# A change to a kernel

A Trainium2 kernel in raw Bass. Each change is traced through the code before it is run; then its result is given, and at the end why.

## The inputs

From the reference program:

~~~python
kernel_name = 'mk_hybrid_d2_jaxref_r8_87a45f'
~~~

The reference program's inputs, by name, type and shape:

~~~text
L0_attn_a_x: float32 [4, 1024, 128]
L0_attn_a_ln_g: float32 [128]
L0_attn_a_ln_b: float32 [128]
L0_attn_a_w_qkv: float32 [128, 384]
L0_attn_a_b_qkv: float32 [384]
L0_attn_a_w_rel: float32 [8, 16]
L0_attn_a_w_out: float32 [128, 128]
L0_attn_a_b_out: float32 [128]
L0_attn_b_rms_w: float32 [128]
L0_attn_b_in_W: float32 [128, 512]
L0_attn_b_in_b: float32 [512]
L0_attn_b_conv_w: float32 [256, 4]
L0_attn_b_conv_b: float32 [256]
L0_attn_b_A_log: float32 [256, 16]
L0_attn_b_dbc_W: float32 [256, 48]
L0_attn_b_dbc_b: float32 [48]
L0_attn_b_dup_W: float32 [16, 256]
L0_attn_b_dup_b: float32 [256]
L0_attn_b_out_W: float32 [256, 128]
L0_attn_b_out_b: float32 [128]
L0_ffn_router_w: float32 [8, 128]
L0_ffn_w13: float32 [8, 128, 512]
L0_ffn_w2: float32 [8, 256, 128]
L1_attn_a_Wq: float32 [128, 128]
L1_attn_a_bq: float32 [128]
L1_attn_a_Wk: float32 [128, 128]
L1_attn_a_bk: float32 [128]
L1_attn_a_Wv: float32 [128, 128]
L1_attn_a_bv: float32 [128]
L1_attn_a_Wg: float32 [128, 3]
L1_attn_a_bg: float32 [3]
L1_attn_a_Wo: float32 [128, 128]
L1_attn_a_bo: float32 [128]
L1_attn_b_q_proj_w: float32 [128, 128]
L1_attn_b_k_proj_w: float32 [128, 128]
L1_attn_b_v_proj_w: float32 [128, 128]
L1_attn_b_b_proj_w: float32 [4, 128]
L1_attn_b_q_conv_w: float32 [128, 4]
L1_attn_b_k_conv_w: float32 [128, 4]
L1_attn_b_v_conv_w: float32 [128, 4]
L1_attn_b_fir_w3: float32 [128, 3]
L1_attn_b_fir_w7: float32 [128, 7]
L1_attn_b_fir_w15: float32 [128, 15]
L1_attn_b_fir_w31: float32 [128, 31]
L1_attn_b_gate_w1: float32 [256, 152]
L1_attn_b_gate_b1: float32 [256]
L1_attn_b_gate_w2: float32 [24, 256]
L1_attn_b_gate_b2: float32 [24]
L1_attn_b_gate_log_temp: float32 [4]
L1_attn_b_alpha_stat: float32 [6]
L1_attn_b_o_norm_w: float32 [32]
L1_attn_b_o_proj_w: float32 [128, 128]
L1_ffn_w1_w: float32 [512, 128]
L1_ffn_w1_s: float32 [512]
L1_ffn_w2_w: float32 [512, 128]
L1_ffn_w2_s: float32 [512]
L1_ffn_h1_w: float32 [512, 512]
L1_ffn_h1_s: float32 [512]
L1_ffn_h2_w: float32 [512, 512]
L1_ffn_h2_s: float32 [512]
L1_ffn_w3_w: float32 [128, 512]
L1_ffn_w3_s: float32 [128]
~~~

## The kernel

This version passes the check below. Parts that the changes do not touch are left out, as marked.

~~~python
from collections import Counter, defaultdict
from contextlib import ExitStack
import itertools
import math
import numpy as np
import concourse.bass as bass
from concourse import mybir
F32 = mybir.dt.float32
BF16 = mybir.dt.bfloat16
F16 = mybir.dt.float16
U32 = mybir.dt.uint32
ALU = mybir.AluOpType
# ... lines 13 to 15 left out
B, T, D = 4, 1024, 128
TILES = B * T // P
TPB = T // P
BANK = 512
# ... lines 20 to 33 left out
    def at(self, n):
        return self.sem, self.base + n
# ... lines 36 to 71 left out
        self.engine, self.ended = engine, signal
# ... lines 73 to 78 left out
        self.before = [None] * len(slots)
    def take(self, by):
        at = self.n % len(self.slots)
        self.n += 1
        self.over[by] += 1
        earlier, self.before[at] = self.before[at], (by, self.over[by])
# ... lines 85 to 94 left out
        self.n, self.before = Counter(), {}
# ... lines 96 to 106 left out
        for piece, after in zip(chain, chain[1:]):
# ... lines 108 to 157 left out
        engine = names.split()[0]
# ... lines 159 to 183 left out
class Norm:
# ... lines 185 to 188 left out
        self.moments = sbuf("ln_moments", [P, TILES, 2])
# ... lines 190 to 232 left out
    def apply(self, dve, b, rescaled=False):
        x, inv, moments, settle = self.net.residual, self.inv, self.moments, Settled(dve, self.step)
# ... lines 235 to 262 left out
    def root(self, act, b):
# ... lines 264 to 279 left out
    def scalar_turned(self, act):
        for c in range(CHUNKS):
            act.wait_ge(*self.turned.at(c + 1))
# ... lines 283 to 290 left out
    def tensor(self, pe):
        for c in range(CHUNKS):
            if c >= len(self.ring):
                pe.wait_ge(*self.featured.at(c + 1 - len(self.ring)))
            self.turn(pe, c, self.ring[c % len(self.ring)]).then_inc(*self.turned.one())
# ... lines 296 to 301 left out
HEADS = 16
HD = D // HEADS
# ... lines 304 to 317 left out
def attention_stage(nc, net):
    with ExitStack() as stack:
# ... lines 320 to 340 left out
        given = ((gain, "a_gain"), (w_rel, "a_rel"), (bias_qk, "a_bqk"), (w_qkv, "a_qkv"), (w_out, "a_out"),
                 (bias_v, "a_bv"), (bias_out, "a_bout"), (select, "head_select"))
# ... lines 343 to 346 left out
        values = sbuf("values", [P, 2, TPB, HEADS, HD + 1])
# ... lines 348 to 357 left out
        sums = sbuf("sums", [P, GROUPS, T])
# ... lines 359 to 483 left out
        with nc.Block() as block:
            @block.sync
            def _(sp):
                net.load_first(sp)
                for buffer, name in given:
                    source = dram[name].rearrange("o d -> d o") if buffer is bias_v else dram[name]
                    sp.dma_start(buffer[:], source).then_inc(*loads.dma())
# ... lines 491 to 538 left out
                def below_sums(b, half):
                    sp.wait_ge(*summed.at(HALVES * GROUPS * (b + 1) - 1 + half))
                    for h in range(GROUP):
                        at = 32 * h + HD
                        sp.dma_start(den_dram[half, 0, :, h, :].unsqueeze(0),
                                     sums[at:at + 1, :, half_of(half)]).then_inc(*below_out.dma())
# ... lines 545 to 602 left out
            def _(pe):
# ... lines 604 to 608 left out
                def prepare(b, i):
                    use = one("prepare", b, i)
                    pe.wait_ge(*loads.at(16 * len(given)))
# ... lines 612 to 616 left out
                    else:
                        for j in range(TPC):
                            cols = use.slot[:, j * P:(j + 1) * P]
                            token = b * T + (TPC * (i - 4) + j) * P
# ... lines 621 to 669 left out
                def weigh(g, half, k):
# ... lines 671 to 676 left out
                    for h in range(GROUP):
                        made = pe.matmul(out_acc[32 * h:32 * h + HD + 1, :],
                                         values[:, b % 2, k, first + h, :],
# ... lines 680 to 682 left out
                def normalise(b, half):
# ... lines 684 to 686 left out
                    for what in range(2 if (b, half) == direct else 1):
                        for group in range(GROUPS):
                            made = pe.matmul(use.slot[32 * group:32 * (group + 1), what, :], select[:, what, :],
                                             sums[:, group, half_of(half)], start=True, stop=True)
# ... lines 691 to 705 left out
            def _(act):
                act.wait_ge(*begun.at(1))
                def root(b):
                    norm.root(act, b)
                def turn(b):
                    if b == 0:
                        act.wait_ge(*loads.at(16 * len(given)))
# ... lines 713 to 717 left out
                def prepare(b, i):
# ... lines 719 to 726 left out
                    else:
# ... lines 728 to 730 left out
                        act.copy(values[:, b % 2, TPC * (i - 4):TPC * (i - 3), :, 0:HD],
# ... lines 732 to 750 left out
                def weigh(g, half, k):
                    if k == TPB - 1:
# ... lines 753 to 755 left out
                        act.copy(sums[:, g % GROUPS, half_of(half)], out_acc).then_inc(*summed.one())
                pieces = {"moments": root, "turn": turn, "prepare": prepare, "bias_row": copy_bias, "turn_peaks": turn_peaks, "exp": exp,
# ... lines 758 to 762 left out
            def _(dve):
                settle = Settled(dve, step)
                norm.begin(dve)
                dve.memset(values[:, :, :, :, HD], 1.0)
# ... lines 767 to 771 left out
                def normalise_input(b):
                    norm.apply(dve, b)
                def make_phi():
                    dve.wait_ge(*table_in.at(16))
                    dve.wait_ge(*loads.at(16 * len(given)))
# ... lines 777 to 817 left out
                pieces = {"moments": take_moments, "norm": normalise_input, "phi": make_phi, "score": score, "peaks": peaks,
# ... lines 819 to 823 left out
EXPERTS, HIDDEN_E = 8, 256
EB = HIDDEN_E // P
def moe_stage(nc, net, name):
    with ExitStack() as stack:
# ... lines 828 to 842 left out
        hidden = sbuf("hidden", [P, 3, EB, 2, BANK], F16)
# ... lines 844 to 854 left out
        turned = net.signals("turned_even turned_odd")
# ... lines 856 to 859 left out
        loads = ((0, 1), (1, 2), (2, 4), (4, EXPERTS))
        weights_in = net.signals("w_first_in w_second_in w_third_in w_rest_in")
        load_of = lambda e_: next(n for n, (_, end) in enumerate(loads) if e_ < end)
        def ahead(j):
# ... lines 864 to 869 left out
            if b < B:
                yield from {0: [("moments", b, 0)], 1: [("moments", b, 1)], 2: [("root", b)], 3: [("apply", b, 0)],
                            4: [("apply", b, 1)], 5: [("turn", b, 0)], 6: [("turn", b, 1)],
                            7: [("logits", b), ("raise", b)], 8: [("choose", b, 0)],
                            9: [("choose", b, 1), ("choose", b, 2)]}.get(at, ())
        def schedule():
            yield "moments", 0, 0
            yield "moments", 0, 1
            yield "root", 0
            for half in range(HALVES):
                yield "apply", 0, half
# ... lines 881 to 909 left out
        with nc.Block() as block:
            @block.sync
            def _(sp):
                w13_in = net.dram["w13"].rearrange("e d i -> d e i")
                w2_in = net.dram["w2"].rearrange("e (k i) d -> i e k d", i=P)
                for n, (first, end) in enumerate(loads):
# ... lines 916 to 919 left out
            def _(pe):
                def turn(b, half):
                    use = uses["turn", b, half]
                    wait_empty(pe, use, (gate_empty, value_empty)[half])
                    norm.turn(pe, HALVES * b + half, use.slot).then_inc(*turned[half].one())
# ... lines 925 to 949 left out
                def down(j):
                    hs, out, e_ = hidden[:, j % 3], outs[j % 2], j % EXPERTS
# ... lines 952 to 965 left out
            def _(act):
                def split(e_):
                    first, end = loads[load_of(e_)]
# ... lines 969 to 975 left out
                def turn(b, half):
                    c = HALVES * b + half
                    act.wait_ge(*turned[half].at(b + 1))
# ... lines 979 to 992 left out
                def keep(j, k):
# ... lines 994 to 997 left out
                    act.activation(hidden[:, j % 3, k, 0, :], exact_sb[:, i % 3, :],
                                   ACT.Copy).then_inc(*hidden_high.one())
                pieces = {"root": lambda b: norm.root(act, b), "ready": make_ready, "split": split, "turn": turn, "raise": raise_,
# ... lines 1001 to 1005 left out
            def _(pool):
                for i in range(EB * units):
                    pool.wait_ge(*hidden_high.at(i + 1))
                    low = hidden[:, i // EB % 3, i % EB, 1, :]
                    if i // EB >= 3:
                        pool.wait_ge(*out_full.at(i // EB - 2))
                    pool.tensor_tensor(low, exact_sb[:, i % 3, :], hidden[:, i // EB % 3, i % EB, 0, :],
                                       ALU.subtract).then_inc(*hidden_low.one())
            @block.vector
            def _(dve):
# ... lines 1016 to 1078 left out
                pieces = {"moments": lambda b, half: norm.take_half_moments(dve, b, half),
                          "apply": lambda b, half: norm.apply_half(dve, b, half), "turn": turn, "split": split,
# ... lines 1081 to 1093 left out
MAMBA_COST = {
    "moments": [("dve", 2.6)], "norm_root": [("act", 0.4)], "rescale": [("dve", 0.7), ("act", 0.4)], "apply": [("dve", 4.1)],
    "features": [("pe", 1.7), ("act", 1.2)], "bias": [("pool port", 5.0)],
    "fill": [("pe", 2.3), ("act", 2.4), ("dve", 3.9)], "gate": [("pe", 2.3), ("act", 1.1)], "silu": [("act", 2.0)],
# ... lines 1098 to 1102 left out
MAMBA_TABLE = {"norm_root": "sqrt", "rescale": "sqrt", "gate": "silu", "silu": "silu", "softplus": "ln", "decay": "exp"}
MAMBA_FILLED_BY = {"decay": "rates", "scan": "inputs"}
def mamba_order():
# ... lines 1106 to 1109 left out
    for b in range(B):
        chains.append([(what, b) for what in ("moments", "norm_root", "rescale", "apply", "features")])
        chains.append([("bias", b)])
        chains.append([("fill", b, m) for m in range(CB)] + [("silu", b)]
# ... lines 1114 to 1119 left out
        needs["bias", b] += [("apply", b)]
        needs["fill", b, 0] += [("features", b)]
        needs["gate", b, 0] += [("features", b)]
        needs["bc", b, 2, 0] += [("gate", b, CB - 1)]
        needs["softplus", b, 0] += [("bc", b, 0, 1)]
        if b:
            rest = "rest" if b > 1 else "first_rest"
            needs["moments", b] += [("features", b - 1)]
            needs["apply", b] += [("bias", b - 1)]
            needs["features", b] += [("fill", b - 1, CB - 1), ("gate", b - 1, CB - 1)]
# ... lines 1130 to 1161 left out
    sums = []
    for b, m, sub in groups:
        sums += [("sum", b, m, sub, half) for half in range(HALVES)]
        needs["sum", b, m, sub, 0] += [("product", b, m, sub, 3)]
        if sub == SUBS - 1:
            sums.append(("gated", b, m))
            needs["gated", b, m] += [("gate", b, m)]
    chains.append(sums)
# ... lines 1170 to 1173 left out
    def frees(piece):
        return None if piece[0] in MAMBA_FILLED_BY.values() else (MAMBA_FILLED_BY.get(piece[0], piece[0]),) + piece[1:]
    return planned(chains, needs, MAMBA_COST, 0.008, {}, MAMBA_TABLE, banks_for, frees)
def mamba_stage(nc, net):
    with ExitStack() as stack_of:
        def sbuf(what, shape, dtype=F32):
            return stack_of.enter_context(nc.sbuf_tensor("mamba_" + what, shape, dtype))
        given = {}
# ... lines 1182 to 1216 left out
        pair = lambda i: ps[:, i:i + 2, :].rearrange("p a t -> p (a t)")
# ... lines 1218 to 1235 left out
        emptied_by = {"features": "act", "fill": "dve", "gate": "act", "bc": "act", "softplus": "dve", "rates": "act",
                      "inputs": "scan", "project": "dve"}
        so_far, emptied_with = Counter(), {}
        for engine in ("act", "dve"):
# ... lines 1240 to 1253 left out
        with nc.Block() as block:
# ... lines 1255 to 1269 left out
            def _(pe):
# ... lines 1271 to 1279 left out
                def features(b):
                    use = steps["features", b]
# ... lines 1282 to 1285 left out
                def fill(b, m):
                    use = steps["fill", b, m]
                    wait_empty(use)
                    pe.wait_ge(*steps_act.at(steps["features", b].over))
# ... lines 1290 to 1338 left out
                pieces = {"features": features, "fill": fill, "gate": gate_, "bc": bc, "softplus": softplus,
# ... lines 1340 to 1344 left out
            def _(act):
# ... lines 1346 to 1352 left out
                def features(b):
                    use = steps["features", b]
# ... lines 1355 to 1376 left out
                def silu(b):
# ... lines 1378 to 1422 left out
                pieces = {"norm_root": lambda b: norm.root(act, b), "rescale": lambda b: norm.second_root(act, b),
                          "features": features, "fill": fill, "gate": gate_, "silu": silu, "bc": bc, "softplus": softplus,
# ... lines 1425 to 1466 left out
            def _(dve):
                settle = Settled(dve, dve_step)
                norm.begin(dve).then_inc(*begun.one())
                def moments(b):
                    norm.take_moments(dve, b)
                def apply(b):
                    if b:
                        dve.wait_ge(*biased.at(b))
                        dve.wait_ge(*steps_full.at(steps["features", b - 1].n))
                    norm.apply(dve, b, rescaled=True)
# ... lines 1477 to 1528 left out
                pieces = {"moments": moments, "rescale": lambda b: norm.rescale(dve, b), "apply": apply, "fill": fill,
# ... lines 1530 to 1540 left out
def sparse_stage(nc, net):
    with ExitStack() as stack:
# ... lines 1543 to 1559 left out
        given = []
# ... lines 1561 to 1584 left out
        values = sbuf("values", [P, B, TPB, HEADS, HD + 1])
        p_values = sbuf("p_values", [P, B, SELECTED // P, HEADS, HD + 1])
        xT = sbuf("xT", [P, B * T])
        sums = sbuf("sums", [P, 2, GROUPS, T])
# ... lines 1589 to 1621 left out
        powers = sums[:].rearrange("p a g (h q) -> p a h g q", h=HALVES)
# ... lines 1623 to 1629 left out
        (loads, begun, key_full, key_act, key_dve, score_full, score_dve, halved, means_made, gates_out, biased,
         block_parts_made, block_below_out, block_below_in, block_inverted, block_inverse_out, block_inverse_in,
         scored, ranked, picked_out, chosen_in, table_in, peaks_made, weighed, summed,
         below_out, last_below_out, inverted, factor_out, factor_in, blended, mixed_made, step, pool_step) = net.signals(
            "loads begun key_full key_act key_dve score_full score_dve halved means_made gates_out biased "
# ... lines 1635 to 1760 left out
        def schedule():
# ... lines 1762 to 1767 left out
            yield "moments", 0
            yield "moments", 1
# ... lines 1770 to 1782 left out
            for b in range(2, B):
                yield "moments", b
# ... lines 1785 to 1865 left out
        with nc.Block() as block:
            @block.sync
            def _(sp):
                for buffer, source in given:
                    sp.dma_start(buffer[:], source).then_inc(*loads.dma())
# ... lines 1871 to 1951 left out
                def below(b, half):
# ... lines 1953 to 1955 left out
                    for kind in range(2):
                        for h in range(GROUP):
                            at = 32 * h + HD
                            sp.dma_start(below_dram[b, half, kind, :, h, :].unsqueeze(0),
                                         sums[at:at + 1, kind, :, columns(half)]).then_inc(*below_out.dma())
# ... lines 1961 to 2003 left out
            def _(pool):
                settle = Settled(pool, pool_step)
                def bias(b):
                    if b == 0:
                        pool.wait_ge(*loads.at(16 * len(given)))
# ... lines 2009 to 2060 left out
            def _(pe):
# ... lines 2062 to 2071 left out
                def qk(b, i):
                    use = one("qk", b, i)
                    if b == i == 0:
                        pe.wait_ge(*loads.at(16 * len(given)))
# ... lines 2076 to 2253 left out
                def weigh(g, half, s):
# ... lines 2255 to 2265 left out
                    else:
                        first = TPC * half + 2 * (s - 2)
                        at = first % TPC
                        for keys, queries, count in ((first, first, 2), (first - 1, first, 1), (first + 1, first + 1, 1)):
# ... lines 2270 to 2272 left out
                            for h in range(GROUP):
                                made = pe.matmul(out_acc[32 * h:32 * h + HD + 1, to:to + count * P],
                                                 values[:, b, keys, head + h, :], w[:, h, col:col + count * P],
                                                 start=count == 2, stop=count == 1, skip_group_check=True)
                    made.then_inc(*weighed.one())
                def make_numerators(b, half):
                    for kind, use in enumerate(uses["numerators", b, half]):
                        pe.wait_ge(*summed.at(sum_no(GROUPS * (b + 1) - 1, half, kind)))
                        wait_empty(pe, use, key_empty)
                        for quad in range(GROUPS):
                            made = pe.matmul(use.slot[32 * quad:32 * (quad + 1), :], select[:, 0, :],
                                             sums[:, kind, quad, columns(half)], start=True, stop=True)
# ... lines 2285 to 2304 left out
            def _(act):
# ... lines 2306 to 2309 left out
                def gate(c):
                    use = one("gate", c)
                    if c == 0:
                        act.wait_ge(*loads.at(16 * len(given)))
# ... lines 2314 to 2338 left out
                def lay(b, c):
                    use = one("lay", b, c)
                    act.wait_ge(*key_full.at(use.n))
                    act.copy(values[:, b, TPC * c:TPC * (c + 1), :, 0:HD],
# ... lines 2343 to 2388 left out
                def keep_sum(g, half, s):
# ... lines 2390 to 2397 left out
                    act.copy(sums[:, kind, quad, columns(half)], out_acc).then_inc(*summed.one())
# ... lines 2399 to 2404 left out
                def below(b, half):
# ... lines 2406 to 2408 left out
                    for kind in range(2):
                        for h in range(GROUP):
                            at = 32 * h + HD
                            act.dma_start(below_dram[b, half, kind, :, h, :].unsqueeze(0),
                                          sums[at:at + 1, kind, :, columns(half)]).then_inc(*last_below_out.dma())
                pieces = {"below": below, "moments": lambda b: norm.root(act, b), "turn": turn, "gate": gate, "qk": qk, "v": v,
# ... lines 2415 to 2421 left out
            def _(dve):
# ... lines 2423 to 2428 left out
                dve.memset(values[:, :, :, :, HD], 1.0)
                dve.memset(p_values[:, :, :, :, HD], 1.0)
                dve.memset(out_acc, 0.0).then_inc(*begun.one())
                def normalise_input(b):
                    norm.apply(dve, b)
                    if b == 0:
                        dve.wait_ge(*loads.at(16 * len(given)))
# ... lines 2436 to 2539 left out
                pieces = {"moments": lambda b: norm.take_moments(dve, b), "norm": normalise_input,
# ... lines 2541 to 2550 left out
def ffn_stage(nc, net, name):
    with ExitStack() as stack:
# ... lines 2553 to 2561 left out
        (scales_in, turned, tokens_high, tokens_low, third_scaled, weights_high, first_low, weights_low, gate_full, full,
         by_act, by_dve, high_made, low_made, pool_step) = net.signals(
            "scales_in turned tokens_high tokens_low third_scaled weights_high first_low weights_low gate_full full "
# ... lines 2565 to 2574 left out
        def ahead(step, layer):
            yield from {(1, 0): [("weights", 3), ("apply", 1, 0), ("apply", 1, 1)],
                        (1, 1): [("tokens", 2), ("tokens", 3)],
                        (2, 0): [("weights", 4)],
                        (2, 1): [("moments", 2, 0), ("moments", 2, 1)],
                        (2, 2): [("moments", 3, 0), ("moments", 3, 1), ("root", 2), ("root", 3)],
                        (3, 0): [("apply", 2, 0)], (3, 1): [("apply", 2, 1)], (3, 2): [("tokens", 4)],
                        (3, 3): [("tokens", 5)], (4, 0): [("apply", 3, 0)], (4, 1): [("apply", 3, 1)],
                        (4, 2): [("tokens", 6)], (4, 3): [("tokens", 7)]}.get((step, layer), ())
        def schedule():
            yield "moments", 0, 0
            yield "moments", 0, 1
            yield "root", 0
            yield "weights", 0
            yield "weights", 1
            yield "apply", 0, 0
            yield "apply", 0, 1
# ... lines 2592 to 2594 left out
            yield "moments", 1, 0
            yield "moments", 1, 1
            yield "root", 1
# ... lines 2598 to 2628 left out
        with nc.Block() as block:
# ... lines 2630 to 2643 left out
            def _(pe):
                def tokens(c):
                    use, = uses["tokens", c]
                    wait_empty(pe, use, empty)
                    norm.turn(pe, c, use.slot).then_inc(*turned.one())
# ... lines 2649 to 2687 left out
            def _(act):
                def tokens(c):
                    use, = uses["tokens", c]
                    act.wait_ge(*turned.at(c + 1))
# ... lines 2692 to 2732 left out
                pieces = {"root": lambda b: norm.root(act, b), "tokens": tokens, "weights": split_weights,
# ... lines 2734 to 2756 left out
            def _(dve):
# ... lines 2758 to 2800 left out
                pieces = {"moments": lambda b, half: norm.take_half_moments(dve, b, half),
                          "apply": lambda b, half: norm.apply_half(dve, b, half), "tokens": tokens, "gated": gated, "wide": wide, "last": last}
# ... lines 2803 to 2813 left out
GATED = KH * BRANCHES
GATE_WIDE = 256
GB = GATE_WIDE // P
LEVELS = 5
FLOOR = 0.05
L2_EPS, O_EPS = 1e-12, 1e-5
LONG = len(FIR_TAPS) - 1
TAP_ORDER = [(k, n) for k in range(max(FIR_TAPS)) for n, count in enumerate(FIR_TAPS) if n != LONG and k < count]
STAT_ORDER = [4, 0, 1, 2, 3, 5]
RAW_ORDER = [1, 0, 2]
PIECE_COST = {
    "moments": [("dve", 1.25)], "norm_root": [("act", 0.5)], "apply": [("dve", 1.1)], "features": [("pe", 0.8), ("act", 0.6)],
    "raw": [("pe", 3.4)], "convolve": [("act", 1.1), ("dve", 3.9)], "beta": [("pe", 3.3), ("act", 1.2)],
    "silu": [("act", 4.2)], "values": [("act", 1.1)],
    "sums": [("pe", 2.0), ("act", 0.35), ("dve", 0.95)], "spread": [("pe", 2.2)], "lengthen": [("act", 1.2)],
    "scale": [("pool port", 4.8), ("dve port", 2.7)], "temper": [("act", 4.5), ("dve", 0.7)],
    "heads": [("pe", 1.2)], "turned": [("act", 1.7)], "cross": [("pe", 1.15), ("dve", 2.4)],
    "level": [("pe", 1.05), ("dve", 0.45)], "grow": [("pe", 1.05), ("dve", 0.9)],
    "uw": [("pe", 1.9), ("act", 0.8)], "keep": [("pe", 4.2)], "kept": [("dve", 0.9), ("act", 0.45)],
    "step": [("pe", 0.33), ("dve", 0.2)], "tap": [("dve port", 1.5)], "scaled": [("act", 0.72)], "long_tap": [("pool port", 1.44)],
    "ruled": [("pe", 1.8), ("dve", 0.7)], "absolute": [("act", 0.63)], "stat": [("pe", 0.65)], "stat_end": [("act", 1.4)],
    "hidden": [("pe", 4.4), ("act", 1.4)], "logit_rows": [("pe", 1.5), ("act", 0.4)], "logits": [("pe", 0.45), ("dve", 0.9), ("act", 0.35)], "mix": [("dve", 1.4)],
# ... lines 2836 to 2844 stand in the diff
            "hidden": 2, "logit_rows": 1, "logits": 1, "sources": 2, "turn": 1, "out": 1}
SHARED = [0, 1, 2, 3, 6, 7]
TABLE = {"norm_root": "sqrt", "beta": "sigmoid", "silu": "silu", "sums": "sqrt", "hidden": "gelu", "logits": "exp", "root": "sqrt"}
def delta_chains():
    chains, needs, halves = [], defaultdict(list), [(b, half) for b in range(B) for half in range(HALVES)]
    for b in range(B):
        keeps = lambda of: [("keep", of, pair) for pair in range(PAIRS)]
        chains.append([("moments", b, 0), ("moments", b, 1), ("norm_root", b), ("apply", b, 0), ("apply", b, 1),
                       ("features", 2 * b), ("features", 2 * b + 1)])
        chains.append([("raw", b, n) for n in RAW_ORDER])
        chains.append([("convolve", b, n) for n in RAW_ORDER] + [("silu", b), ("sums", b), ("spread", b, 1), ("spread", b, 0)])
        chains.append([("lengthen", b, 1), ("lengthen", b, 0)])
        for n in RAW_ORDER:
            needs["convolve", b, n] += [("raw", b, n)]
        for n in range(2):
            needs["lengthen", b, n] += [("spread", b, n)]
        chains.append([("values", b)])
        needs["values", b] += [("silu", b)]
        chains.append([("beta", b)])
        chains.append([("scale", b)])
        needs["scale", b] += [("lengthen", b, 0), ("beta", b), ("values", b)]
        needs["raw", b, RAW_ORDER[0]] += [("features", 2 * b + 1)]
        needs["beta", b] += [("raw", b, RAW_ORDER[-1])]
        if b:
            needs["raw", b, RAW_ORDER[0]] += [("values", b - 1)]
            needs["silu", b] += [("scale", b - 1)]
            needs["moments", b, 0] += [("convolve", 0, RAW_ORDER[-1]) if b == 1 else ("features", 2 * b - 1)]
        if b >= 2:
            needs["raw", b, RAW_ORDER[0]] += keeps(b - 2)
        if b >= 3:
            needs["raw", b, RAW_ORDER[0]] += [("sources", b - 3, 1, TPC - 1)]
        for way in range(2):
            chain = []
            for pair in range(way, PAIRS, 2):
                chain += ([("cross", b, pair)]
                          + [(what, b, pair, level) for level in range(1, LEVELS) for what in ("level", "grow")]
                          + [("uw", b, pair), ("keep", b, pair)])
                chains += [[("heads", b, pair), ("turned", b, pair)], [("kept", b, pair)]]
                of_way = ("keep",) + divmod(PAIRS * b + pair - 2, PAIRS)
                needs["heads", b, pair] += [("scale", b)] + ([of_way] if b or pair > 1 else [])
                needs["uw", b, pair] += [("turned", b, pair)]
                needs["kept", b, pair] += [("keep", b, pair)]
# ... lines 2887 to 2891 left out
        needs["step", b, 0] += [("kept", b, pair) for pair in range(PAIRS)] + ([("step", b - 1, CPB - 2)] if b else [])
        taps = [("tap", b, i) for i in range(len(TAP_ORDER))]
        needs[taps[0]] += [("values", b)] + ([("sources", b - 1, 1, TPC - 1)] if b else [("features", CHUNKS - 1)])
# ... lines 2895 to 2905 left out
    chains.append([("temper",)])
    needs["temper",] += [("scale", 0)]
    for no, (b, half) in enumerate(halves):
        before = halves[no - 1] if no else None
# ... lines 2910 to 2912 left out
        needs["ruled", b, half] += [("sources", b - 1, 1, TPC - 1)] if b else [("features", CHUNKS - 1)]
        chains.append([("stat", b, half, i) for i in range(BRANCHES)]
                      + [(what, b, half) for what in ("stat_end", "hidden", "logit_rows", "logits", "mix")])
        chains.append([("absolute", b, half, i) for i in range(BRANCHES)])
        for i in range(BRANCHES):
            needs["stat", b, half, i] += [("absolute", b, half, i)]
            if no or i > 1:
                needs["absolute", b, half, i] += [("stat", b, half, i - 2) if i > 1 else ("stat",) + before + (BRANCHES - 2 + i,)]
        needs["absolute", b, half, 0] += [("values", b)] + ([("absolute",) + before + (BRANCHES - 1,)] if no else [])
        needs["absolute", b, half, 1] += [("tap", b, len(TAP_ORDER) - 1)]
        needs["absolute", b, half, 4] += [("long_tap", b, FIR_TAPS[LONG] - 1, HALVES - 1)]
        needs["absolute", b, half, 5] += [("ruled", b, half)]
        needs["logits", b, half] += [("temper",)]
        chains.append([("sources", b, half, t) for t in range(TPC)])
        for t in range(TPC):
            needs["token", b, half, t] += [("sources", b, half, t)]
        chains.append([("token", b, half, t) for t in range(TPC)]
                      + [(what, b, half) for what in ("square", "root", "o_scale", "turn", "out")])
        needs["sources", b, half, 0] += [("mix", b, half)]
        if no:
            needs[first] += [("stat_end",) + before]
            needs["stat_end", b, half] += [("logit_rows",) + before]
            needs["logit_rows", b, half] += [("logits",) + before]
            needs["sources", b, half, 0] += [("out",) + before]
    return chains, needs
def delta_order():
    chains, needs = delta_chains()
    def banks_for(piece, full, reserved):
# ... lines 2941 to 2943 left out
        if piece[0] == "raw":
# ... lines 2945 to 2951 left out
    def frees(piece):
        if piece[0] == "stat_end":
            return ("stat",) + piece[1:] + (0,)
        return None if piece[0] == "stat" or piece[0] in DELTA_FILLED_BY.values() else filled_by(piece)
    return planned(chains, needs, PIECE_COST, URGENCY, AHEAD, TABLE, banks_for, frees, ("cross", "keep"))
def delta_stage(nc, net):
    with ExitStack() as stack:
        def sbuf(what, shape, dtype=F32):
            return stack.enter_context(nc.sbuf_tensor("delta_" + what, shape, dtype))
        given = []
# ... lines 2962 to 2968 left out
        early = len(given)
# ... lines 2970 to 2999 left out
        absolute = sbuf("absolute", [P, 2, BANK])
        stats = sbuf("stats", [32, BANK])
        hidden = sbuf("hidden", [P, GB, BANK])
        logit_rows = sbuf("logit_rows", [P, P])
# ... lines 3004 to 3011 left out
        temper = sbuf("temper", [P, 2, GATED])
        eps = sbuf("eps", [P, 2])
        ps = stack.enter_context(nc.psum_tensor("delta_ps", [P, 8, BANK], F32))
        inv_temp, soft = temper[:, 0, :], temper[:, 1, :]
# ... lines 3016 to 3019 left out
        (early_loads, loads, begun, softened, tempered, gained, wide_full, wide_act, wide_dve, cross_full, cross_act, cross_dve,
         diag_full, diag_dve, first_taps, silued, squared, unit, k_scaled, q_scaled, beta_v, turned_back,
         kept_w, tapped, long_scaled, long_added, absolute_made, stat_summed, stat_act, shifted, raised, combined, squared_o, summed_o, rooted_o,
         scaled_o, step, act_step) = net.signals(
            "early_loads loads begun softened tempered gained wide_full wide_act wide_dve cross_full cross_act cross_dve "
# ... lines 3025 to 3031 left out
        by_act = {"features": 1, "beta": 2, "spread": 2, "heads": 2, "uw": 2, "sums": 1, "hidden": 2, "logit_rows": 1, "turn": 1}
        by_dve = {"raw": 1, "step": 1, "ruled": 1, "logits": 1, "sources": 2, "out": 1}
        emptied_with, so_far, kept, turns = {}, Counter(), {}, {}
        for engine, kinds in (("act", by_act), ("dve", by_dve)):
# ... lines 3036 to 3039 left out
        for engine, kinds in (("act", ("keep",)), ("dve", ("cross",)), ("dve", ("level", "grow"))):
# ... lines 3041 to 3044 left out
        for piece in order["dve"]:
            if piece[0] == "kept":
                kept[filled_by(piece)] = len(kept) + 1
# ... lines 3048 to 3051 left out
        for piece in order["pe"]:
# ... lines 3053 to 3056 left out
            if piece[0] == "raw":
# ... lines 3058 to 3071 left out
        all_kept = lambda b: max(kept[piece] for piece in keeps_of(b))
# ... lines 3073 to 3087 left out
        with nc.Block() as block:
            @block.sync
            def _(sp):
                for n, (buffer, from_dram) in enumerate(given):
                    sp.dma_start(buffer[:], from_dram).then_inc(*(early_loads if n < early else loads).dma())
# ... lines 3093 to 3115 left out
            def _(pe):
# ... lines 3117 to 3119 left out
                def features(c):
                    use = one("features", c)
# ... lines 3122 to 3127 left out
                def project_raw(b, n):
                    use = one("raw", b, n)
                    if b == 0 and n == RAW_ORDER[0]:
                        pe.wait_ge(*early_loads.at(16 * early))
                        pe.wait_ge(*begun.at(1))
                    if n == RAW_ORDER[0]:
                        pe.wait_ge(*wide_act.at(one("features", HALVES * b + 1).over))
# ... lines 3135 to 3143 left out
                def sum_squares(b):
                    use = one("sums", b)
# ... lines 3146 to 3173 left out
                def turn_heads(b, pair):
                    if b == pair == 0:
                        pe.wait_ge(*loads.at(16 * (len(given) - early)))
# ... lines 3177 to 3219 left out
                def values_and_keys(b, pair):
# ... lines 3221 to 3223 left out
                    for tile, use in enumerate(uses["uw", b, pair]):
# ... lines 3225 to 3231 left out
                def keep_products(b, pair):
                    use, kat, uw = one("keep", b, pair), kat_all[:, pair % 2], uw_all[:, pair % 2]
                    with_w, with_u = use.slot[:, :, 0], use.slot[:, :, 1]
                    pe.wait_ge(*wide_act.at(one("uw", b, pair).over))
                    pe.wait_ge(*cross_dve.at(crosses["cross", b, pair].over))
                    wait_empty(use)
                    for tile in range(2):
                        for h in range(KH):
                            out = slice(KC * h, KC * (h + 1))
                            for product_of in range(3):
                                for c in range(CPT):
                                    rows = slice(KC * c, KC * (c + 1))
                                    u, w = uw[rows, tile, h, 0, :], uw[rows, tile, h, 1, :]
# ... lines 3245 to 3277 left out
                def stat(b, half, i):
                    use, no, p = one("stat", b, half, 0), HALVES * b + half, STAT_ORDER[i]
                    if i == 0:
                        if no == 0:
                            pe.wait_ge(*loads.at(16 * (len(given) - early)))
                        wait_empty(use)
                    pe.wait_ge(*absolute_made.at(BRANCHES * no + i + 1))
                    for t in range(TPC):
                        made = pe.matmul(use.slot[32 * t:32 * (t + 1), 0:P], stat_select[:, p, :],
                                         absolute[:, i % 2, t * P:(t + 1) * P], start=i == 0, stop=i == BRANCHES - 1)
                    made.then_inc(*stat_summed.one())
                def gate_hidden(b, half):
                    for m, use in enumerate(uses["hidden", b, half]):
# ... lines 3291 to 3294 left out
                def rows_of_logits(b, half):
                    use = one("logit_rows", b, half)
                    pe.wait_ge(*wide_act.at(one("hidden", b, half).over))
                    wait_empty(use)
                    terms = [(w_logit[:, m, :], hidden[:, m, :]) for m in range(GB)] + [(w_alpha[:], stats[:])]
# ... lines 3300 to 3304 left out
                def gate_logits(b, half):
                    use = one("logits", b, half)
                    pe.wait_ge(*wide_act.at(one("logit_rows", b, half).over))
                    wait_empty(use)
                    pe.transpose(use.slot[:, 0:P], logit_rows[:], net.ident[:]).then_inc(*wide_full.one())
# ... lines 3310 to 3337 left out
                pieces = {"features": features, "raw": project_raw, "beta": project_beta, "sums": sum_squares,
                          "spread": spread_over_heads, "heads": turn_heads, "cross": cross_products,
                          "level": level_product, "grow": grow, "uw": values_and_keys, "keep": keep_products,
                          "step": state_step, "ruled": ruled, "stat": stat, "hidden": gate_hidden,
                          "logit_rows": rows_of_logits, "logits": gate_logits, "sources": sources, "turn": turn, "out": out}
# ... lines 3343 to 3346 left out
            def _(act):
                settle = Settled(act, act_step)
                act.wait_ge(*begun.at(1))
                def features(c):
                    use = one("features", c)
                    act.wait_ge(*wide_full.at(use.n))
                    norm.copy_turned(act, c, use.slot).then_inc(*wide_act.one())
                def temper_gates():
                    act.wait_ge(*loads.at(16 * (len(given) - early)))
# ... lines 3356 to 3359 left out
                def first_tap(b, n):
                    use = one("raw", b, n)
# ... lines 3362 to 3376 left out
                def silu(b):
                    outs = (q_all[:, b % 3, :], k_all[:, b % 2, :])
                    act.wait_ge(*wide_dve.at(one("raw", b, RAW_ORDER[-1]).over))
# ... lines 3380 to 3387 left out
                def values(b):
                    v = v_all[:, b % 3, HISTORY:]
                    act.activation(v, v, ACT.Silu).then_inc(*silued.one())
                def root_lengths(b):
                    use = one("sums", b)
# ... lines 3393 to 3408 left out
                def copy_uw(b, pair):
                    for tile, use in enumerate(uses["uw", b, pair]):
# ... lines 3411 to 3413 left out
                def copy_kept(b, pair):
# ... lines 3415 to 3419 left out
                    act.wait_ge(*kept_w.at(kept["keep", b, pair]))
                    act.copy(by_two(mine[:, :, 1]), use.slot[:, :, 1]).then_inc(*cross_act.one())
                def take_absolute(b, half, i):
# ... lines 3423 to 3433 left out
                    act.activation(absolute[:, i % 2, :], source(b, half, p, columns(half)),
                                   ACT.Abs).then_inc(*absolute_made.one())
                def stat_end(b, half):
                    use, no = one("stat", b, half, 0), HALVES * b + half
                    if no:
                        act.wait_ge(*wide_full.at(before_half("logit_rows", b, half).n))
# ... lines 3440 to 3444 left out
                def scaled(b, k, half):
                    at = HISTORY + k - FIR_TAPS[LONG] + 1 + half * BANK
                    tap = sum(FIR_TAPS[:LONG]) + k
                    if k == half == 0:
                        if b == 0:
                            act.wait_ge(*loads.at(16 * (len(given) - early)))
# ... lines 3451 to 3459 left out
                def gate_hidden(b, half):
                    for m, use in enumerate(uses["hidden", b, half]):
                        act.wait_ge(*wide_full.at(use.n))
                        act.activation(hidden[:, m, :], use.slot, ACT.Gelu,
                                       bias=b_gate[:, m:m + 1]).then_inc(*wide_act.one())
                def rows_of_logits(b, half):
                    use = one("logit_rows", b, half)
                    act.wait_ge(*wide_full.at(use.n))
                    act.copy(logit_rows[:], use.slot[:, 0:P]).then_inc(*wide_act.one())
# ... lines 3469 to 3475 left out
                def root(b, half):
# ... lines 3477 to 3483 left out
                pieces = {"norm_root": lambda b: norm.root(act, b), "features": features, "temper": temper_gates,
                          "convolve": first_tap, "beta": sigmoid, "silu": silu, "values": values, "sums": root_lengths, "lengthen": copy_spread, "turned": copy_turned,
                          "scaled": scaled, "uw": copy_uw, "kept": copy_kept, "absolute": take_absolute, "stat_end": stat_end, "hidden": gate_hidden,
                          "logit_rows": rows_of_logits, "logits": gate_logits, "square": square, "root": root, "turn": turn}
# ... lines 3488 to 3491 left out
            def _(dve):
# ... lines 3493 to 3498 left out
                def temper_gates():
                    dve.wait_ge(*loads.at(16 * (len(given) - early)))
# ... lines 3501 to 3508 left out
                def other_taps(b, n):
                    use = one("raw", b, n)
                    out = (q_all[:, b % 3, :], k_all[:, b % 2, :], v_all[:, b % 3, HISTORY:])[n]
                    dve.wait_ge(*first_taps.at(3 * b + RAW_ORDER.index(n) + 1))
                    for k in range(TAPS - 1):
                        by = TAPS - 1 - k
                        made = dve.scalar_tensor_tensor(out[:, by:], use.slot[:, 0:T - by], conv_w[:, n, k:k + 1],
                                                        out[:, by:], ALU.mult, ALU.add)
                        if k < TAPS - 2:
                            settle(made)
                    made.then_inc(*wide_dve.one())
                def invert_lengths(b):
                    dve.wait_ge(*wide_act.at(one("sums", b).over))
                    dve.reciprocal(roots[:], roots[:]).then_inc(*unit.one())
                def scale(b):
                    k, beta, kbq = k_all[:, b % 2, :], beta_all[:, b % 2], kbq_all[:, b % 2]
                    dve.wait_ge(*k_scaled.at(b + 1))
                    dve.tensor_tensor(kbq[:, 0], chunked(k), chunked(beta), ALU.mult)
                    dve.wait_ge(*silued.at(b + 1))
                    dve.tensor_tensor(beta, v_all[:, b % 3, HISTORY:], beta, ALU.mult).then_inc(*beta_v.one())
                def cross_products(b, pair):
                    way, use, earlier = pair % 2, crosses["cross", b, pair], way_free(b, pair)
# ... lines 3531 to 3536 stand in the diff
                    dve.tensor_tensor(at, slot[:, :, :, 0:KC], mask(0), ALU.mult)
                    dve.tensor_tensor(t1, slot[:, :, :, 0:KC], mask(LEVELS + 2), ALU.mult)
                    dve.tensor_tensor(kat[:, :, :, 1, :], slot[:, :, :, KC:], mask(1),
                                      ALU.mult).then_inc(*cross_dve.one())
                    dve.wait_ge(*cross_dve.at(use.over))
                    settle(dve.tensor_tensor(nT, t1, identity, ALU.add))
                    dve.transpose(flat(n), flat(nT)).then_inc(*turned_back.one())
                def level_product(b, pair, level):
                    use = one("level", b, pair, level)
                    dve.wait_ge(*diag_full.at(use.n))
                    dve.tensor_tensor(t_all[:, pair % 2], grid_of(use.slot), mask(2 + level),
                                      ALU.mult).then_inc(*diag_dve.one())
                def grow(b, pair, level):
                    use, way = one("grow", b, pair, level), pair % 2
                    n, nT = n_all[:, way, 0], n_all[:, way, 1]
                    dve.wait_ge(*diag_full.at(use.n))
                    if level < LEVELS - 1:
                        dve.tensor_tensor(n, n, grid_of(use.slot), ALU.add).then_inc(*diag_dve.one())
                        dve.wait_ge(*diag_dve.at(use.over))
                        dve.transpose(flat(nT), flat(n)).then_inc(*turned_back.one())
                    else:
                        dve.wait_ge(*turned_back.at(turns["grow", b, pair, level - 1]))
# ... lines 3559 to 3580 left out
                def add_tap(b, i):
# ... lines 3582 to 3585 left out
                    if i == 0:
                        dve.wait_ge(*silued.at(b + 1))
                        if b == 0:
                            dve.wait_ge(*loads.at(16 * (len(given) - early)))
                            dve.wait_ge(*wide_full.at(one("features", CHUNKS - 1).n))
# ... lines 3591 to 3599 left out
                def ruled(b, half):
# ... lines 3601 to 3604 left out
                    elif half == 0:
                        dve.wait_ge(*wide_full.at(one("features", CHUNKS - 1).n))
# ... lines 3607 to 3624 left out
                def mix(b, half):
# ... lines 3626 to 3633 left out
                def token(b, half, t):
# ... lines 3635 to 3650 left out
                def root(b, half):
                    dve.wait_ge(*squared_o.at(HALVES * b + half + 1))
                    dve.tensor_reduce(sum_o, heads(o_sq), AX_X, ALU.add).then_inc(*summed_o.one())
                def o_scale(b, half):
# ... lines 3655 to 3664 left out
                pieces = {"moments": lambda b, half: norm.take_half_moments(dve, b, half),
                          "apply": lambda b, half: norm.apply_half(dve, b, half), "temper": temper_gates, "convolve": other_taps, "sums": invert_lengths, "scale": scale, "cross": cross_products,
                          "level": level_product, "grow": grow, "kept": keep_products, "step": state_step,
                          "tap": add_tap, "ruled": ruled, "logits": gate_logits, "mix": mix, "token": token,
                          "root": root, "o_scale": o_scale, "out": out}
# ... lines 3670 to 3674 left out
def build_network(nc, dram, stages=STAGES):
    net = Net(nc, dram)
    with ExitStack() as stack:
        def load(name, shape):
            return stack.enter_context(nc.sbuf_tensor("w_" + name, shape, F32))
        net.residual = stack.enter_context(nc.sbuf_tensor("residual", [P, TILES, P], F32))
# ... lines 3681 to 3822 left out
    before = np.where(i[None, :] > i[:, None], 0.0, MASKED)
# ... lines 3824 to 3866 left out
~~~

## The check

Each version is built for the chip and then run in the instruction-level simulator with its race detector on. The run must end, and the outputs must be finite and agree with the reference within bounds. A version can fail by a data race, a semaphore race, a deadlock, NaN or inf, wrong values, a read of memory that it has not written, or a refusal by the build. The simulator fills memory that was never written with NaN and refuses most reads of bytes that still belong to an earlier tile. The race detector takes semaphore waits and drains, with what follows from them, as order. Queue order serves between TensorE's matmuls and transposes, except in the row-tile case below; on another engine it does not order a compute instruction's write after an earlier compute instruction's read, whatever the distance. It also counts as data races, when nothing orders them, two engines on one PSUM bank and 32-partition quadrant, reads included; two matmuls from different row tiles of one tiling mode into one bank and quadrant; and two Pool instructions in which different Q7 cores both read or both write the same 16 partitions, the cores being counted from each operand's start partition. A wait on an engine's compute instruction covers its earlier compute instructions. Most reads of SBUF or PSUM bytes last written under another tensor's name are refused, padding included.

## Change 1, to the kernel above

~~~diff
--- before.py
+++ after.py
@@ -2836,9 +2836,9 @@
     "sources": [("pe", 1.1)], "token": [("dve", 2.65)], "square": [("act", 0.65)], "root": [("dve", 0.7), ("act", 0.35)],
     "o_scale": [("dve", 1.0)], "turn": [("pe", 1.0), ("act", 0.6)], "out": [("pe", 2.0), ("dve", 0.7)]}
 DELTA_FILLED_BY = {"convolve": "raw", "lengthen": "spread", "turned": "heads", "kept": "keep", "token": "sources"}
-URGENCY = 0.004
-AHEAD = {"kept": 1.5, "root": 1.5, "sums": 0.5, "norm_root": 0.5, "uw": 0.5, "raw": 2, "hidden": 0.5, "temper": -2, "o_scale": -0.5,
-         "values": -0.5, "apply": -2, "silu": -1, "turned": -0.5, "mix": -0.5, "moments": -0.5}
+URGENCY = 0.0016
+AHEAD = {"features": 0.5, "silu": 1.5, "norm_root": 1, "token": 0.5, "o_scale": 0.5, "turn": 1, "logit_rows": 1, "mix": 0.5,
+         "absolute": -0.5}
 def filled_by(piece):
     return (DELTA_FILLED_BY.get(piece[0], piece[0]),) + piece[1:]
 BANKS_OF = {"features": 1, "beta": 2, "sums": 1, "spread": 2, "heads": 2, "uw": 2, "step": 1, "ruled": 1,
@@ -3531,6 +3531,8 @@
                     at, kat, t1 = at_all[:, way], kat_all[:, way], t_all[:, way]
                     n, nT = n_all[:, way, 0], n_all[:, way, 1]
                     slot = use.slot[:, :, 0]
+                    if b == pair == 0:
+                        dve.wait_ge(*loads.at(16 * (len(given) - early)))
                     if earlier:
                         dve.wait_ge(*cross_full.at(earlier.n))
                     dve.wait_ge(*cross_full.at(use.n))
~~~

### Trace

1. Hunk 1 replaces `URGENCY` 0.004 by 0.0016 and the table `AHEAD`. Both are passed to `planned(chains, needs, PIECE_COST, URGENCY, AHEAD, TABLE, banks_for, frees, ("cross", "keep"))`, so the issue order of the delta stage's pieces on PE, ACT and DVE and the bank assignment can change. No shape, buffer or semaphore name changes. Hunk 2 adds, in the DVE `cross_products`, a wait on `loads` for b == pair == 0, before the waits on `cross_full`.

2. Names in the new table: features, silu, norm_root, token, o_scale, turn, logit_rows, mix, absolute. Each names a piece in `delta_chains`. Keys that vanished (kept, root, sums, uw, raw, hidden, temper, values, apply, turned, moments) would need a default; the body of `planned` is left out, but the old table also lacked keys such as `scale` and `cross`, which were planned, so a missing key has a value.

3. Can the new wait hang? SP runs `for n, (buffer, from_dram) in enumerate(given)` and starts every load with no wait inside the loop. Of these, `len(given) - early` increment `loads` by a DMA's 16, which is exactly `16 * (len(given) - early)`. Nothing in that loop depends on DVE, so the value arrives. The wait asks for the full total, which no partial set of increments can reach, so the shared semaphore gives no ambiguous early pass.

4. Which bytes does it cover? `mask(0)`, `mask(LEVELS + 2)`, `mask(1)` and `identity` are DVE reads that may lie in late loads. If the new plan puts cross(0, 0) before `temper_gates` and `add_tap(0, 0)`, whose waits on `loads` used to be possible cover, the new line closes it. If cross(0, 1) came first, does cover remain? `turn_heads` on PE waits `loads` at b == pair == 0; the order of the two heads rests partly on lines left out, so this is not settled beyond that.

5. Other late-load readers on a moved schedule. PE `stat` waits `loads` when no == 0 and i == 0. ACT `gate_hidden` reads `b_gate` after `wide_full.at(use.n)`, and PE hidden(0, 0) follows stat(0, 0) in the chain, so the wait carries over. ACT `scaled`, DVE `add_tap` and both `temper_gates` wait themselves. PE `project_raw` waits `early_loads` in full. Moving temper does not expose these.

6. Are wait values stale after reordering? `one("raw", b, n).n`, `.over`, `crosses[...]`, `kept[filled_by(piece)]` and `turns[...]` are read from the planned order; `for piece in order["dve"]` recounts `kept`. Fixed values remain: `first_taps.at(3 * b + RAW_ORDER.index(n) + 1)` follows the convolve chain in RAW_ORDER; at b = 0, n = 1 it is 1, and at b = 3, n = 2 it is 12. `silued.at(b + 1)` counts `values`; raw(b) needs values(b-1), so they stay in order. `absolute_made.at(BRANCHES * no + i + 1)` is 1 for the first and 48 for the last with six branches and eight halves; each half's absolute 0 needs the previous half's last.

7. Buffers with few copies, now that logit_rows, silu and absolute move. Can ACT overwrite `hidden` while PE reads it? `stat_end` waits `wide_full` of the previous half's logit_rows, and hidden comes after stat_end in the chain. Can ACT overwrite `logit_rows` before PE's transpose? The need `("logits",) + before` puts the transpose earlier on PE, matmuls complete in program order according to the Trainium skill's TensorE page, and ACT waits for the later logit_rows product. `absolute[:, i % 2]` has the needs `("stat", b, half, i - 2)`; its waits are in lines left out.

8. Silu raised to 1.5: silu(b) still needs scale(b-1), and `act.wait_ge(*wide_dve.at(one("raw", b, RAW_ORDER[-1]).over))` waits for DVE's last tap. `values` writes v in place with no wait of its own printed, but its need on silu places it after that wait on ACT. `copy_kept` waits `kept_w` by its recounted number.

9. Could the new order deadlock? One plan yields all the engine orders under the same chains and needs, which include ring reuse such as `keeps(b - 2)` and `("sources", b - 3, 1, TPC - 1)`. Bank waits come from uses numbered in that order. No cross-engine cycle shows in the printed lines; parts of `banks_for` are left out.

10. Weighing: the change is a reordering whose waits are recomputed or held by explicit needs, plus a satisfiable guard. The riskiest access is DVE's first read of the masks, closed by `dve.wait_ge(*loads.at(16 * (len(given) - early)))`. The remaining risk is an unprinted wait that relied on the old order, which would show as a data race. The forecast is a pass.

Verdict before the run: it passes the check (chance of passing: 78 in 100).

### Result

The version passed the check. It also gave the right result on a Trainium2 chip.

## Why change 1 passed

A near version failed with a data race:

~~~text
RaceCondition: Single-core race (core 0)
READ(delta_masks) without proper synchronization with prior op WRITE(delta_masks) that updates out_full_61 to 112, but this READ only waited on out_full_61 >= 96. The prior op is SDMA packets on HWDGE queue of SP (qSPDynamicHW) engines 0,1,2,3,4,5,6,7,8,9,10,11,12,13,14,15 (#1042 on engine 0).
Prior Instruction I-38114 :  SP DMACopy out=[dt.float32@delta_masks_set:[[256, 128], [1, 256]]] in=[dt.float32@in_d_masks_set:[[256, 128], [1, 256]]] queue=qSPDynamicHW mode=Copy oob_is_err=True cce_op=AluOpType.bypass single_packet=False ant_dge_precooked=True  update:S[out_full_61]+=16
[cut]
~~~

From that version to this one:

~~~diff
--- before.py
+++ after.py
@@ -3532,4 +3532,6 @@
                     n, nT = n_all[:, way, 0], n_all[:, way, 1]
                     slot = use.slot[:, :, 0]
+                    if b == pair == 0:
+                        dve.wait_ge(*loads.at(16 * (len(given) - early)))
                     if earlier:
                         dve.wait_ge(*cross_full.at(earlier.n))
~~~

The weak place is the first mask read in DVE's `cross_products`: `mask(0)`, `mask(LEVELS + 2)`, `mask(1)`. SP fills the masks by DMA. The printed waits before it, on `cross_full`, count PE products. They cover the load only if something earlier on PE or DVE, or on an engine they had waited for, waited for `loads`. No printed need puts `heads`, where PE waits for the loads, or `temper` before `cross`, so the planner decides, and hunk 1 changes its weights.

The near version differs by two lines only: `if b == pair == 0:` and `dve.wait_ge(*loads.at(16 * (len(given) - early)))`. Without them the message reports a read of `delta_masks` ordered only to 96, while its DMA brings the semaphore to 112. The reader is cut from the message; likely it is a mask product in `cross_products`. The message calls the semaphore `out_full_61`; likely that is the one behind `loads`, since `at` adds a base.

The rule, from the message and the DMA page, is that a wait on a DMA's semaphore covers a read of its data only at the DMA's full completion count. The added wait asks for every late load. The earlier passing kernel has no such line; likely its plan put another `loads` wait first, but the planner is not printed.

The trace in hindsight. The forecast was right, and step 4 decided it: it named the mask reads in late loads and the line that closes them. 

Recounted: `first_taps` gives 1 for b = 0, n = 1 and 12 for b = 3, n = 2; `absolute_made` ends at 6 * 7 + 6 = 48.

Step 4's doubt whether cross(0, 1) could come first, step 7's unprinted waits for `absolute` and step 9's left-out parts of `banks_for` were open. The pass settles them for this plan in the simulator; another plan is not run. Step 2 rested on the left-out body of `planned`. The right result on the chip is separate evidence.

To carry over. When a change alters planner weights, check each first read of a DMA-loaded buffer for a wait on its load that holds in the new order, not one that another piece happened to supply earlier.
